# A change to a kernel

A Trainium2 kernel in raw Bass. Each change is traced through the code before it is run; then its result is given, and at the end why.

## The inputs

From the reference program:

~~~python
kernel_name = 'mk_recurrent_d2_jaxref_r8_63f2a5'
~~~

The reference program's inputs, by name, type and shape:

~~~text
L0_attn_x: float32 [2, 1024, 512]
L0_attn_Wq: float32 [512, 16, 32]
L0_attn_bq: float32 [16, 32]
L0_attn_Wk: float32 [512, 16, 8]
L0_attn_bk: float32 [16, 8]
L0_attn_Wv: float32 [512, 16, 8]
L0_attn_bv: float32 [16, 8]
L0_ffn_gate_w: float32 [513, 3]
L0_ffn_gate_b: float32 [3]
L0_ffn_w1: float32 [3, 512, 512]
L0_ffn_b1: float32 [3, 512]
L0_ffn_w2: float32 [3, 512, 512]
L0_ffn_b2: float32 [3, 512]
L1_attn_Wq: float32 [512, 512]
L1_attn_Wk: float32 [128, 512]
L1_attn_Wv: float32 [128, 512]
L1_attn_Wo: float32 [512, 512]
L1_ffn_qweight_gu: uint32 [64, 2752]
L1_ffn_qzeros_gu: uint32 [4, 344]
L1_ffn_scales_gu: float32 [4, 2752]
L1_ffn_g_idx_gu: int32 [512]
L1_ffn_qweight_down: uint32 [172, 512]
L1_ffn_qzeros_down: uint32 [10, 64]
L1_ffn_scales_down: float32 [10, 512]
L1_ffn_g_idx_down: int32 [1376]
~~~

## The kernel

This version passes the check below. Parts that the changes do not touch are left out, as marked.

~~~python
import math
from contextlib import ExitStack
import concourse.bass as bass
from concourse import mybir
F32 = mybir.dt.float32
F32R = mybir.dt.float32r
U32 = mybir.dt.uint32
I32 = mybir.dt.int32
ALU = mybir.AluOpType
ACT = mybir.ActivationFunctionType
AX = mybir.AxisListType
P = 128
B, T, E = 2, 1024, 512
TOKENS = B * T
TILES = TOKENS // P
CH = 512
CHUNKS = TOKENS // CH
TPC = CH // P
KT = E // P
D, H, HKV = 16, 32, 8
# ... lines 21 to 23 left out
QKV = 3 * D * HKV + EXPERTS + 1
# ... lines 25 to 34 left out
class Shared:
    def __init__(self, nc, ctx):
        self.ident = place(nc, "ident", [P, P], F32, 203.5)
        self.xb = place(nc, "xb1", [P, 2, TPC, E], F32, 0)
        self.wqkv = place(nc, "wqkv", [P, QKT // P, E], F32, 123.5)
        self.x1_stored, self.x_in, self.w_in = (ctx.enter_context(nc.semaphore("d_" + n)) for n in ("x1_stored", "xin0", "w_in"))
def layer0(nc, shared, x, Wq, bq, Wk, bk, Wv, bv, gate_w, gate_b, w1, b1, w2, b2, ident_d, strength_d, x1_d, next_qkv):
    with ExitStack() as ctx:
# ... lines 43 to 50 left out
        SL, UB, WB, AB = 2, 3, 3, 3
# ... lines 52 to 58 left out
        xb = [place(nc, "xb_first", [P, TPC, E], F32, 171.5), sb("xb_second", [P, TPC, E]), sb("xb_third", [P, TPC, E])]
        xth, xtl = sb("xth", [P, KT, CH], F32R), sb("xtl", [P, KT, CH], F32R)
# ... lines 61 to 71 left out
        sc, at = sb("sc", [P, D, D]), sb("at", [P, D, D])
        so = sb("so", [P, D, HKV])
        ident, ones = shared.ident, sb("ones", [P, P])
# ... lines 75 to 90 left out
        bank = ctx.enter_context(nc.psum_tensor("bank", [P, 8, 512], F32))
# ... lines 92 to 123 left out
        def piece(c):
            return (xb[0][:, :, :], xb[1][:, :, :], xb[2][:, :, :], moe[:, :, :])[c]
        def piece_in(c):
            return (xin[0], xin[1], xin[2], x3_in)[c]
        def turn_bank(t):
            return bank[:, (0, 2, 0, 3)[t]]
# ... lines 130 to 137 left out
        def _(sp):
            for c in range(2):
                sp.dma_start(xb[c][:, :, :], xv[:, c]).then_inc(xin[c], 16)
# ... lines 141 to 144 left out
            sp.dma_start(xb[2][:, :, :], xv[:, 2]).then_inc(xin[2], 16)
# ... lines 146 to 169 left out
            for c in range(CHUNKS):
                u = c % UB
                sp.wait_ge(x1_ready, (c + 1) * TPC)
                sp.dma_start(x1v[:, c], xb[u][:, :, :]).then_inc(xout[u], 16)
                if c == 0:
                    sp.wait_ge(xout[0], 16)
                    sp.dma_start(xb[0][:, :, :], xv[:, UB]).then_inc(xin[0], 16)
                    sp.wait_ge(w1_ready, 3)
                    weights(7, second[1])
                if c == 2:
                    sp.wait_ge(w1_ready, SL * B)
                    sp.dma_start(shared.xb[:, 0], x1v[:, 0]).then_inc(shared.x_in, 16)
# ... lines 182 to 189 left out
        def _(pool):
# ... lines 191 to 196 left out
            def scales(c):
                tiles = slice(c * TPC, c * TPC + TPC)
                pool.wait_ge(mean_done, c + 1)
                pool.tensor_scalar(veps[:, tiles], mean_var[:, tiles, 1], EPS, None, ALU.add)
                pool.drain()
                pool.tensor_tensor(rstd[:, tiles], veps[:, tiles], neg_half[:, tiles], ALU.pow)
                pool.drain()
                pool.tensor_tensor(nmr[:, tiles], nmean[:, tiles], rstd[:, tiles], ALU.mult).then_inc(rstd_done, 1)
# ... lines 205 to 224 left out
            scales(0)
            scales(1)
# ... lines 227 to 232 left out
            scales(2)
# ... lines 234 to 237 left out
            scales(3)
# ... lines 239 to 251 left out
        def _(act):
            act.dma_start(ident[:, :], ident_d).then_inc(ident_in, 16)
# ... lines 254 to 280 left out
            def normalize(c, t):
# ... lines 282 to 287 left out
                act.activation(xn[:, t % 2], xb[c % UB][:, t], ACT.Identity, bias=nmr[:, k:k + 1],
                               scale=rstd[:, k:k + 1]).then_inc(xn_ready, 1)
            def high_part_x(c, t):
# ... lines 291 to 293 left out
                act.activation(xth[:, :, t * P:t * P + P], turn_bank(t).rearrange("p (k q) -> p k q", k=KT),
# ... lines 295 to 302 left out
            def functions(c, m):
# ... lines 304 to 307 left out
                for i, f in enumerate((ACT.Tanh, (ACT.Silu, ACT.Gelu)[s])):
                    to = (t0[:, m % 2], bank[:, 2 + m % 2])[i]
                    mm = act.activation(to, bank[:, 2 + m % 2], f, bias=b1m[:, b, s, i, n:n + 1], scale=msk[:, b, s, i:i + 1])
                mm.then_inc(act_ready, 1)
# ... lines 312 to 386 left out
        def _(dve):
# ... lines 388 to 398 left out
            def low_part_x(c, t):
                dve.wait_ge(xth_ready, c * TPC + t + 1)
                dve.tensor_tensor(xtl[:, :, t * P:t * P + P], turn_bank(t).rearrange("p (k q) -> p k q", k=KT),
                                  xth[:, :, t * P:t * P + P].bitcast(F32), ALU.subtract).then_inc(xtl_ready, 1)
# ... lines 403 to 556 left out
            def finish(c, t):
# ... lines 558 to 562 left out
                dve.tensor_tensor(xb[c % UB][:, t], gate_bank(c, t), xb[c % UB][:, t], ALU.add).then_inc(x1_ready, 1)
            def second_biases():
                dve.wait_ge(small_in, 48)
                dve.tensor_tensor(em[:, :], ident[0:BR, 0:EXPERTS], ident[0:BR, 32:BR], ALU.add)
# ... lines 567 to 652 left out
        def _(pe):
            def turn(c, t):
# ... lines 655 to 660 left out
                for e in range(KT):
                    mm = pe.transpose(turn_bank(t)[:, e * P:e * P + P], xn[:, t % 2, e * P:e * P + P], ident[:, :])
                mm.then_inc(tp_ready, 1)
            def project(c):
                for t in range(TPC):
# ... lines 666 to 670 left out
                    for k in range(KT):
                        mm = three(pe, project_bank(t)[:, 0:QKV], xth[:, k, t * P:t * P + P], xtl[:, k, t * P:t * P + P],
                                   w3h[:, k], w3l[:, k], k == 0, k == KT - 1)
                    mm.then_inc(qkv_ps, 1)
# ... lines 675 to 680 left out
            def first_product(c, m):
# ... lines 682 to 688 left out
                for k in range(KT):
                    mm = three(pe, bank[:, 2 + m % 2], w1h[:, s, k, n * P:n * P + P], w1l[:, s, k, n * P:n * P + P],
                               xth[:, k], xtl[:, k], k == 0, k == KT - 1)
                mm.then_inc(f1_ps, 1)
            def second_product(c, m):
# ... lines 694 to 697 left out
                for t in range(TPC):
                    out = bank[:, 4 + t]
                    if n == 0:
                        if s > 0:
                            pe.wait_ge(moe_first, c * TPC + t + 1)
                        elif c > 0:
                            pe.wait_ge(moe_ready, (c - 1) * TPC + t + 1)
                        pe.matmul(out, b2on[:, c // 2, s], b2r[:, :], start=True, stop=False)
                    mm = three(pe, out, ah[:, g % AB, t * P:t * P + P], al[:, g % AB, t * P:t * P + P], w2h[:, s, n], w2l[:, s, n],
                               False, n == KT - 1)
                mm.then_inc(f2_step, 1)
# ... lines 709 to 754 left out
M_ROW = 2 * PART
STACKS = 3
# ... lines 757 to 769 left out
SPARE = 3
# ... lines 771 to 774 left out
    at = (c - TURN_MAXIMA) % NC
# ... lines 776 to 791 left out
def layer1(nc, shared, Wo, qw_gu, qz_gu, sc_gu, gi_gu, qw_d, qz_d, sc_d, gi_d, rotate_d, cos_d, sin_d, shift_d,
# ... lines 793 to 798 left out
    with ExitStack() as ctx:
# ... lines 800 to 804 left out
        xth, xtl = place(nc, "xth1", [P, KT, TOKENS], F32R, 48), place(nc, "xtl1", [P, KT, TOKENS], F32R, 80)
        hot_gu, hot_d = place(nc, "hot_gu", [2 * SG, E], F32R, 112), place(nc, "hot_d", [2 * SD, INTER], F32R, 114)
        sd, zd = place(nc, "sd", [2 * SD, E], F32R, 119.375), place(nc, "zd", [SD, E], F32R, 121.375)
        ident, wqkv = shared.ident, shared.wqkv
        lane_shift = place(nc, "lane_shift", [P, 1], U32, 123.375)
        OT = QKT // P
        ROT = OT - 1
# ... lines 812 to 814 left out
        xb = shared.xb
# ... lines 816 to 833 left out
        for i, at in enumerate((123.5, 147.5)):
# ... lines 835 to 847 left out
        kst = [place(nc, f"kst{u}", [P, 2, T], F32R, at) for u, at in enumerate((120, 136, 179.5))]
        vst = place(nc, "vst", [P, STACKS, QB, 2 * D], F32, 144)
        mx, mx_first = place(nc, "mx", [P, STACKS, 2, 2, QB], F32, 147), place(nc, "mx_first", [P, 2, 2, QB], F32, 147.375)
        prob, ctxt = place(nc, "prob", [P, 2, HG, CH], F32, 147.5), place(nc, "ctxt", [P, HALF, CH], F32, 163.5)
        rden = place(nc, "rden", [P, QPH, HG], F32, 167.5)
        ctx_sb = place(nc, "ctx_sb", [P, NG, QB, HG * D], F32, 48)
        wn = v_all[:, 0:KT * E // (QB * 2 * D)].rearrange("p n b d -> p (n b d)").rearrange("p (o e) -> p o e", o=KT)
        woh, wol = place(nc, "woh", [P, KT, E], F32R, 187.5), place(nc, "wol", [P, KT, E], F32R, 195.5)
        x1 = place(nc, "x1", [P, TILES, E], F32, 80)
        th, ct = place(nc, "th", [P, 2, E], F32, 128), place(nc, "ct", [P, 2, E], F32, 132)
        cth, ctl = place(nc, "cth", [P, 2, KT, P], F32R, 136), place(nc, "ctl", [P, 2, KT, P], F32R, 140)
        bank = ctx.enter_context(nc.psum_tensor("d_bank", [P, 8, 512], F32))
        spare = [bank[:, 0], bank[:, 1], bank[:, 7]]
        score_bank = [bank[:, 2:4], bank[:, 4:6]]
        sum_bank = bank[:, 6]
        w_in, rotate_in, table_in = shared.w_in, sem("rotate_in"), sem("table_in")
        s_in, s_made, s_out, idb_in = sem("s_in"), sem("s_made"), sem("s_out"), sem("idb_in")
        xin = [shared.x_in, sem("xin1")]
        q_out = [sem(f"q_out{u}") for u in range(HALVES)]
        w_tp, w_hi, w_lo = sem("w_tp"), sem("w_hi"), sem("w_lo")
        stats_done, rstd_done, xn_ready = sem("stats_done"), sem("rstd_done"), sem("xn_ready")
        tp_ready, xth_ready, xtl_ready = sem("tp_ready"), sem("xth_ready"), sem("xtl_ready")
        proj_ps, qf_ready, rot_ps, qc_ready, rope_ready = (sem(n) for n in ("proj_ps", "qf_ready", "rot_ps", "qc_ready", "rope_ready"))
        qh_ready, ql_ready, q_free, v_tp, v_ready = (sem(n) for n in ("qh_ready", "ql_ready", "q_free", "v_tp", "v_ready"))
        sz_in, qw_in2 = sem("sz_in"), sem("qw_in2")
        qw_in = [sem(f"qw_in{u}") for u in range(2)]
        hot_ready, row_ps, unpacked, w_ready = sem("hot_ready"), sem("row_ps"), sem("unpacked"), sem("w_ready")
        f1_ps, silu_ready, h_ready, hh_ready, hl_ready = (sem(n) for n in ("f1_ps", "silu_ready", "h_ready", "hh_ready", "hl_ready"))
        f2_tile, f2_ps, acc_ready = sem("f2_tile"), sem("f2_ps"), sem("acc_ready")
        const_in, cleared = sem("const_in"), sem("cleared")
        qk_in = [sem(f"qk_in{u}") for u in range(STACKS)]
        m_in = [sem(f"m_in{u}") for u in range(STACKS)]
        spare_ps, spare_free, mx_ready = (sem(n) for n in ("spare_ps", "spare_free", "mx_ready"))
        st_ps, exp_done, masked, av_done, vst_ready = (sem(n) for n in ("st_ps", "exp_done", "masked", "av_done", "vst_ready"))
        ctxt_ready, ctx_ready = sem("ctxt_ready"), sem("ctx_ready")
        wo_in, x_in = sem("wo_in"), sem("x_in")
        wo_tp, wo_hi, wo_lo = sem("wo_tp"), sem("wo_hi"), sem("wo_lo")
        ct_ready, ct_tp, cth_ready, ctl_ready, out_ps, out_ready = (
            sem(n) for n in ("ct_ready", "ct_tp", "cth_ready", "ctl_ready", "out_ps", "out_ready"))
        read_ps, th_ready, th_used = sem("read_ps"), sem("th_ready"), sem("th_used")
        y_out = [sem(f"y_out{u}") for u in range(2)]
# ... lines 889 to 896 stand in the diff
            return c * ROT + k
        def row_banks(s, b, n):
            if s == 0:
                return (0, 1) if (b, n) == (1, 1) else (6, 7)
            return 2 * (n % 2), 2 * (n % 2) + 1
        def piece_number(s, b, n):
            return b * 3 + (6 * s + n)
        PIECES = [(0, "gu"), (1, "gu"), (2, "down")]
        def tile(s, b, u, n):
            return (b * 2 + u) * len(STEPS[s]) + (CHUNKS * sum(len(STEPS[k]) for k in range(s)) + n)
        def slot(s, u, n):
            return n if len(STEPS[s]) == 2 else u
        def gate_slot(s, b, u, n):
            return slot(s, u, n) if s < LAST else 0 if isinstance(b, int) and b * 2 + u == 0 else 1
        def each_pair(eng, body):
            for s in range(LAST):
                with eng.Fori(0, CHUNKS // 2) as b:
                    body(s, b)
        def ahead_of(n):
            return min(2, NG - 1 - n)
        FULL = tasks(2)
        FIRST_USES = NI + 1 + EARLY
        assert len(FULL) % SPARE == 0
        def use(n, at):
            return n * len(FULL) + (FIRST_USES - 1 + at - (EARLY if ahead_of(n) == 0 else 0))
        def use_of(n, name):
            return use(n, [t for _, t, _ in tasks(ahead_of(n))].index(name))
        TAIL = use(NG - 1, len(tasks(0)))
        def spare_bank(number):
            return spare[number % 2 if number < NI else number % SPARE]
        def freed(number):
            return number - 1 if number < NI else number if number < NI + SPARE else number - SPARE + 1
        def todo(n, c):
            for at, (cc, task, s) in enumerate(tasks(ahead_of(n))):
                if cc == c and not (n == 0 and task == "turn the group before"):
                    yield use(n, at + (1 if n == 0 and c < HEAD else 0)), task, s
        def span(h, k):
            return max(0, k * P - h * CH)
        def diagonal(h, k):
            return k * P >= h * CH
        DIAG = 2 * sum(diagonal(*unit) for unit in UNITS)
# ... lines 938 to 944 left out
        def _(sp):
# ... lines 946 to 962 left out
            def scales(s):
                if s > 1:
                    sp.wait_ge(w_ready, 6 * (s - 1) + 1)
                tiles = STEPS[s]
                f0, w = tiles[0] * P, sum(FW[n] for n in tiles)
                for scr, dst in ((s_gu_scr, sz), (z_gu_scr, zz)):
                    sp.dma_start(dst[:, s % 2, :, 0:w].bitcast(F32), scr.rearrange("r (h f) -> r h f", h=2)[:, :, f0:f0 + w]).then_inc(sz_in, 16)
# ... lines 970 to 985 left out
            sp.dma_start(xb[:, 1], x1v[:, 1]).then_inc(xin[1], 16)
# ... lines 987 to 1000 left out
            def keep_small_arrays():
                sp.wait_ge(s_made, 1)
                sp.dma_start(gi_scr[0:E].rearrange("(p c) -> p c", p=P), idf[:, 0:IG]).then_inc(s_out, 16)
                sp.dma_start(gi_scr[E:].rearrange("(p c) -> p c", p=IR), idf[0:IR, IG:]).then_inc(s_out, 16)
                sp.wait_ge(s_out, 32)
                sp.wait_ge(w_lo, OT)
                sp.dma_start(idb, gi_scr.rearrange("(o k) -> o k", o=1).broadcast_to([2 * SD, E + INTER])).then_inc(idb_in, 16)
                spread = lambda a, n: a.rearrange("g f -> (g f)").rearrange("(p c) -> p c", p=n)
                sp.dma_start(spread(s_gu_scr[0:SG], P), sgh[:, :].bitcast(F32)).then_inc(s_out, 16)
                sp.dma_start(spread(s_gu_scr[SG:], P), sgl[:, :].bitcast(F32)).then_inc(s_out, 16)
                sp.dma_start(spread(z_gu_scr, ZR), zf[:, :]).then_inc(s_out, 16)
                sp.dma_start(sd[SD:].bitcast(F32), sdl[:, :].bitcast(F32)).then_inc(s_out, 16)
            def stored(r):
                sp.wait_ge(q_out[r % HALVES], (r // HALVES + 1) * 32)
                sp.sem_inc(q_free, 1)
            def reload(c):
                sp.wait_ge(tp_ready, c * TPC - TPC + 1)
                sp.dma_start(xb[:, c % 2], x1v[:, c]).then_inc(xin[c % 2], 16)
            heads = P // D
            sp.sem_inc(unpacked, 1)
            quants(0, 0, *PIECES[0])
            quants(0, 0, *PIECES[1])
            sp.wait_ge(shared.x1_stored, 32)
            reload(2)
            keep_small_arrays()
            sp.dma_start(mask[:, :], mask_d).then_inc(const_in, 16)
            sp.dma_start(fixed[:, :, :], fixed_d).then_inc(const_in, 16)
            for c in range(CHUNKS):
                b, u = c // 2, c % 2
                for m in range(ROT):
                    r = rope(c, m)
                    sp.wait_ge(ql_ready, r + 1)
                    if m < ROT - 1:
                        at = b * (HKV * G) + m * heads
                        dst = q_scr[at:at + heads]
                    else:
                        dst = k_scr[b * HKV:b * HKV + HKV]
                    for n, part in enumerate((qh, ql)):
                        sp.dma_start(dst[:, n, :, u * CH:u * CH + CH], part[:, r % HALVES].bitcast(F32)).then_inc(q_out[r % HALVES], 16)
                    if r >= HALVES - 1:
                        stored(r - HALVES + 1)
# ... lines 1042 to 1053 stand in the diff
                if s > 0:
                    scales(s + 1)
                with sp.Fori(0, CHUNKS // 2) as b:
                    for n, kind in PIECES:
                        quants(s + 1, b, n, kind)
            for n in range(STACKS):
                sp.wait_ge(cleared, n + 1)
                load(n)
            maxima(0)
            for n in range(NG - 1):
                maxima(n + 1)
                if n + STACKS < NG:
                    sp.wait_ge(st_ps, n * NC + NC)
                    load(n + STACKS)
                if n == NG // 2:
                    sp.wait_ge(vst_ready, NG // 2)
                    sp.dma_start(wn, Wo.rearrange("(o p) e -> p o e", p=P)).then_inc(wo_in, 16)
                if n >= NG // 2 and n < NG // 2 + CHUNKS:
                    c = n - NG // 2
                    sp.dma_start(x1[:, c * TPC:c * TPC + TPC], x1v[:, c]).then_inc(x_in, 16)
            for t in range(TILES):
                sp.wait_ge(out_ready, t + 1)
                sp.dma_start(outv[:, t], x1[:, t]).then_inc(y_out[t % 2], 16)
            for u in range(2):
                sp.wait_ge(y_out[u], 16 * (TILES // 2))
        @block.gpsimd
        def _(pool):
            def values(n):
                pool.tensor_copy(vst[:, n % STACKS].rearrange("p b d -> p (b d)"),
                                 v_all[:, n].rearrange("p b d -> p (b d)")).then_inc(vst_ready, 1)
            def context(t):
                if t >= 2:
                    pool.wait_ge(ct_tp, t - 1)
                b, qb = t // QB, t % QB
                pool.tensor_copy(ct[:, t % 2].rearrange("p (g d) -> p g d", g=HKV),
                                 ctx_sb[:, b * HKV:b * HKV + HKV, qb]).then_inc(ct_ready, 1)
            pool.sem_inc(qc_ready, 2)
            pool.memset(v_all[:, :, :, D:], 0.0)
            pool.memset(neg_half[:, :], -0.5)
            pool.drain()
            pool.memset(v_all[:, :, :, D:D + 1], 1.0)
            pool.drain()
            def scales(c):
                pool.wait_ge(stats_done, c + 1)
                pool.tensor_scalar(veps[:, :], mv[:, :, 1], EPS, None, ALU.add)
                pool.drain()
                pool.wait_ge(tp_ready, c * TPC + 1)
                pool.tensor_tensor(rstd[:, :], veps[:, :], neg_half[:, :], ALU.pow)
                pool.drain()
                pool.tensor_tensor(nmr[:, :], mv[:, :, 0], rstd[:, :], ALU.mult)
                pool.drain()
                pool.tensor_scalar(nmr[:, :], nmr[:, :], -1.0, None, ALU.mult).then_inc(rstd_done, 1)
            scales(0)
            pool.wait_ge(table_in, 32)
            for c in range(CHUNKS):
                u = c % 2
                if c + 1 < CHUNKS:
                    scales(c + 1)
                for m in range(ROT):
                    r = rope(c, m)
                    pool.wait_ge(qf_ready, c * OT + m + 3)
                    if r >= 2:
                        pool.wait_ge(ql_ready, r - 1)
                    pool.tensor_tensor(qc[:, r % 2], qf[:, m % 2], cos[:, u * CH:u * CH + CH], ALU.mult).then_inc(qc_ready, 1)
            pool.wait_ge(cleared, 1)
            values(0)
            for n in range(NG):
                for c in range(NC):
                    h, k = UNITS[c // 2]
                    if diagonal(h, k):
                        pool.wait_ge(exp_done, n * NC + c + 1)
                        p = prob[:, c // 2 % 2, c % 2 * 2:c % 2 * 2 + 2, span(h, k):span(h, k) + P]
                        pool.affine_select(out=p, in_=p, compare_op=ALU.is_ge, fill=0.0, base=0,
                                           pattern=[[0, 2], [1, P]], channel_multiplier=-1).then_inc(masked, 1)
                    if c == HEAD and n + 1 < NG:
                        if n > 0:
                            pool.wait_ge(av_done, n * NU)
                        values(n + 1)
                    if n == NG - 1 and c == HEAD + 1:
                        pool.wait_ge(st_ps, (NG - 1) * NC)
                        pool.wait_ge(ctx_ready, 2 * HKV)
                        context(0)
                        context(1)
            for t in range(2, TILES):
                if t == QB:
                    pool.wait_ge(ctx_ready, 2 * NG)
                context(t)
        @block.scalar
        def _(act):
            act.sem_inc(qf_ready, 2)
            def normalize(c, tiles):
                act.wait_ge(xin[c % 2], c // 2 * 16 + 16)
                act.wait_ge(rstd_done, c + 1)
                act.wait_ge(tp_ready, c * TPC + 1)
                for t in tiles:
                    act.activation(xb[:, c % 2, t], xb[:, c % 2, t], ACT.Identity, bias=nmr[:, t:t + 1],
                                   scale=rstd[:, t:t + 1]).then_inc(xn_ready, 1)
            def high_parts(c, tiles):
# ... lines 1152 to 1158 stand in the diff
                act.activation(wth[:, :, o * P:o * P + P], bank[:, 2 + o].rearrange("p (k q) -> p k q", k=KT),
                               ACT.Copy).then_inc(w_hi, 1)
            normalize(0, range(TPC))
            high_parts(0, range(TPC))
            def round_rope(r):
                act.wait_ge(rope_ready, r + 3)
                if r >= HALVES:
                    act.wait_ge(q_free, r - HALVES + 1)
                act.activation(qh[:, r % HALVES], qc[:, r % 2], ACT.Copy).then_inc(qh_ready, 1)
            for c in range(CHUNKS):
                for m in range(OT):
                    act.wait_ge(proj_ps, c * OT + m + 1)
                    if m == 1:
                        act.wait_ge(v_tp, c + 1)
                    else:
                        act.wait_ge(qc_ready, c * ROT + 2 + max(0, m - 1))
                        act.wait_ge(rot_ps, c * ROT + 2 + max(0, m - 1))
                    act.activation(qf[:, m % 2], bank[:, 2 + m % 2], ACT.Copy).then_inc(qf_ready, 1)
                    if m >= 1 and c * ROT + m >= 2:
                        round_rope(c * ROT + m - 2)
                    if c + 1 < CHUNKS:
                        if m in (0, 1):
                            normalize(c + 1, (2 * m, 2 * m + 1))
                        if m in (2, 4):
                            high_parts(c + 1, (m - 2, m - 1))
            round_rope(CHUNKS * ROT - 1)
            act.wait_ge(q_free, CHUNKS * ROT - 2)
            def body(s, b):
                for u in range(2):
                    for n in range(len(STEPS[s])):
                        k, v, rows = tile(s, b, u, n), slot(s, u, n), FW[STEPS[s][n]]
                        act.wait_ge(f1_ps, k + 1)
                        act.wait_ge(hl_ready, k + 1)
                        if s == 0 and n == 1:
                            act.wait_ge(q_free, CHUNKS * ROT - 1)
                        act.activation(hs[0:rows, v], bank[0:rows, 2 * gate_slot(s, b, u, n)], ACT.Silu).then_inc(silu_ready, 1)
                        act.wait_ge(h_ready, k + 3)
                        if n + 1 < len(STEPS[s]):
                            act.wait_ge(f2_tile, b * 2 + (s * CHUNKS + u + 1))
                        else:
                            before = b * 2 + u if s < LAST else max(0, b * 2 + u - 1)
                            act.wait_ge(f2_ps, before * TPC + (s * TILES + 1))
# ... lines 1201 to 1244 left out
        def _(dve):
# ... lines 1246 to 1282 left out
            def product(s, b, u, n, between=lambda: None):
# ... lines 1284 to 1288 left out
                if s == 0:
                    dve.wait_ge(q_free, CHUNKS * ROT)
# ... lines 1291 to 1312 left out
            def statistics(c):
                u = c % 2
                dve.wait_ge(xin[u], c // 2 * 16 + 16)
                dve.wait_ge(tp_ready, c * TPC + 1)
                for t in range(TPC):
                    dve.bn_stats(stats[:, t], xb[:, u, t])
                dve.drain()
                for t in range(TPC):
                    dve.bn_aggr(mv[:, t], stats[:, t])
                dve.drain().then_inc(stats_done, 1)
            def small_arrays():
                dve.wait_ge(s_in, 9 * 16)
                dve.tensor_copy(idf[:, 0:IG], idx[:, 0:IG])
                dve.tensor_copy(idf[0:IR, IG:], idx[0:IR, IG:])
                dve.tensor_copy(sgh[:, :], sg[:, :])
                dve.tensor_copy(sd[0:SD], sdn)
                for packed, out, rows in ((zg, zu, ZR), (zdp, zdu, SD)):
                    n = packed.shape[1]
                    dve.tensor_tensor(out[:, :, :], packed[:, :].rearrange("p (c o) -> p c o", o=1).broadcast_to([rows, n, PACK]),
                                      shift[0:rows, :].rearrange("p (o i) -> p o i", o=1).broadcast_to([rows, n, PACK]),
                                      ALU.logical_shift_right)
                dve.drain()
                dve.tensor_tensor(sgl[:, :], sg[:, :], sgh[:, :].bitcast(F32), ALU.subtract)
                dve.tensor_tensor(sdl[:, :], sdn, sd[0:SD].bitcast(F32), ALU.subtract)
                for out in (zu, zdu):
                    dve.tensor_scalar(out[:, :, :], out[:, :, :], 15, None, ALU.bitwise_and)
                groups = ((slice(0, P), slice(0, IG), SG), (slice(0, IR), slice(IG, IG + IC), SD))
                for rows, at, n in groups:
                    dve.tensor_scalar(neg[rows, at], idf[rows, at], 0.0, float(n), ALU.is_lt, ALU.mult)
                dve.drain()
                dve.tensor_scalar(zf[:, :], zu[:, :, :].rearrange("p c i -> p (c i)"), 1.0, None, ALU.add)
                dve.tensor_scalar(zd[:, :], zdu[:, :, :].rearrange("p c i -> p (c i)"), 1.0, None, ALU.add)
                for rows, at, n in groups:
                    dve.tensor_tensor(idf[rows, at], idf[rows, at], neg[rows, at], ALU.add)
                dve.drain()
                for rows, at, n in groups:
                    dve.tensor_scalar(idf[rows, at], idf[rows, at], 0.0, float(n - 1), ALU.max, ALU.min)
                dve.drain().then_inc(s_made, 1)
            def hot_groups():
                dve.wait_ge(idb_in, 16)
                dve.tensor_scalar(hot_gu[:, :], idb[0:2 * SG, 0:E], row[0:2 * SG, 0:1], None, ALU.is_equal)
                dve.tensor_scalar(hot_d[:, :], idb[:, E:], row[:, 1:2], None, ALU.is_equal)
            def low_parts(c, tiles):
# ... lines 1356 to 1362 stand in the diff
                dve.tensor_tensor(ql[:, r % HALVES], qc[:, r % 2], qh[:, r % HALVES].bitcast(F32), ALU.subtract).then_inc(ql_ready, 1)
            def values(c):
                dve.wait_ge(v_tp, c + 2)
                for t in range(TPC):
                    last = dve.tensor_copy(v_all[:, c // 2 * HKV:c // 2 * HKV + HKV, c % 2 * TPC + t, 0:D],
                                           value_bank(c)[:, t * P:t * P + P].rearrange("p (g d) -> p g d", d=D))
                last.then_inc(v_ready, 1)
            statistics(0)
            for o in range(OT):
                dve.wait_ge(w_hi, o + 1)
                dve.tensor_tensor(wtl[:, :, o * P:o * P + P], bank[:, 2 + o].rearrange("p (k q) -> p k q", k=KT),
                                  wth[:, :, o * P:o * P + P].bitcast(F32), ALU.subtract).then_inc(w_lo, 1)
            low_parts(0, range(TPC))
            dve.wait_ge(table_in, 32)
            for c in range(CHUNKS):
                u = c % 2
                if c + 1 < CHUNKS:
                    statistics(c + 1)
                if c == 0:
                    small_arrays()
                else:
                    values(c - 1)
                for m in range(ROT):
                    r = rope(c, m)
                    dve.wait_ge(rot_ps, r + 3)
                    dve.tensor_tensor(bank[:, 4 + r % 2], bank[:, 4 + r % 2], sin[:, u * CH:u * CH + CH], ALU.mult)
                    dve.drain()
                    dve.wait_ge(qc_ready, r + 3)
                    dve.tensor_tensor(qc[:, r % 2], bank[:, 4 + r % 2], qc[:, r % 2], ALU.add).then_inc(rope_ready, 1)
                    if r > 0:
                        low_rope(r - 1)
                    if c + 1 < CHUNKS and m in (1, 3):
                        low_parts(c + 1, (m - 1, m))
                    if (c, m) == (1, 0):
                        hot_groups()
                        dve.drain()
                        pick(0, 0)
                    if (c, m) in MADE:
                        n = MADE[c, m]
                        if n == 0:
                            dve.wait_ge(s_out, 96)
# ... lines 1404 to 1411 stand in the diff
            def clear(u):
                dve.tensor_copy(kst[u][:, :, :], fixed[:, :, :].broadcast_to([P, 2, T])).then_inc(cleared, 1)
            def item(n, s, number):
                u = n % STACKS
                h, q, at, w = ITEMS[s]
                sc = spare_bank(number)[:, 0:w]
                dve.wait_ge(spare_ps, number + 1)
                if at + w == (q + 1) * P:
                    dve.tensor_tensor_reduce(sc, sc, mask[:, CH - w:CH], 1.0, LEAST, ALU.add, ALU.max,
                                             mx[:, u, h % 2, h // 2, q:q + 1]).then_inc(spare_free, 1)
                else:
                    dve.tensor_reduce(mx_first[:, h % 2, h // 2, q:q + 1], sc, AX.X, ALU.max).then_inc(spare_free, 1)
                if s == NI - 1:
                    dve.drain()
                    more = mx[:, u, :, :, QPH:]
                    dve.tensor_tensor(more, more, mx_first[:, :, :, QPH:], ALU.max).then_inc(mx_ready, 1)
                    dve.drain()
            def items(first):
                for s in range(first, first + 2):
                    item(0, s, s)
            def maxima(n, number):
                dve.wait_ge(spare_ps, number + 1)
                dve.tensor_copy(mt[:, n % STACKS], spare_bank(number)[0:HG * QB, 0:P]).then_inc(spare_free, 1)
            def normalize(n, h, number):
                dve.drain()
                dve.wait_ge(spare_ps, number + 1)
                turned = spare_bank(number).rearrange("p (b h d) -> p b h d", h=HG, d=2 * D)
                dve.reciprocal(rden[:, :, :], turned[:, :, :, D])
                dve.drain()
                dve.tensor_tensor(ctx_sb[:, n, h * QPH:(h + 1) * QPH].rearrange("p b (h d) -> p b h d", d=D),
                                  turned[:, :, :, 0:D], rden[:, :, :].rearrange("p b (h o) -> p b h o", o=1).broadcast_to([P, QPH, HG, D]),
                                  ALU.mult).then_inc(spare_free, 1)
                dve.drain().then_inc(ctx_ready, 1)
            def turn_weights(o):
                dve.wait_ge(wo_hi, o + 1)
                dve.tensor_tensor(wol[:, :, o * P:o * P + P], k4(spare[o % SPARE]), woh[:, :, o * P:o * P + P].bitcast(F32),
                                  ALU.subtract).then_inc(wo_lo, 1)
            def low_part(t):
                dve.wait_ge(cth_ready, t + 1)
                dve.tensor_tensor(ctl[:, t % 2], k4(bank[:, t % 2]), cth[:, t % 2].bitcast(F32), ALU.subtract).then_inc(ctl_ready, 1)
            def finish(t):
                u, a, x = t % 2, acc[:, t], x1[:, t]
                dve.wait_ge(th_ready, t + 1)
# ... lines 1455 to 1482 left out
            for n in range(NG):
                for c in range(NC):
                    for number, task, s in todo(n, c):
                        if task == "items":
                            item(n + 1, s, number)
                        elif task == "early":
                            item(n + 2, s, number)
                        elif task == "turn maxima":
                            maxima(n + 1, number)
                        elif task == "turn half":
# ... lines 1493 to 1506 left out
        def _(pe):
# ... lines 1508 to 1526 left out
            def gate_up(s, b, u, n, between=lambda: None, beside=lambda i: None):
# ... lines 1528 to 1532 left out
                for h in range(2):
                    if h == 1:
                        between()
                    for c in range(KT):
                        mm = three(pe, bank[0:rows, 2 * v + h], wgh[s % 2][:, c, h, n * P:n * P + rows],
                                   wgl[s % 2][:, c, h, n * P:n * P + rows], xth[:, c, now], xtl[:, c, now], c == 0, c == KT - 1)
                        if h == 1 and c == KT - 1:
                            mm.then_inc(f1_ps, 1)
                        if c % 2 == 1:
                            beside(h * 2 + c // 2)
            def down(s, b, u, n, beside=lambda i: None):
                k, v, rows = tile(s, b, u, n), slot(s, u, n), FW[STEPS[s][n]]
                if n == 0:
                    pe.wait_ge(acc_ready, (b * 2 + u) * TPC + s * TILES + 1)
                pe.wait_ge(hl_ready, k + 3)
                last = n == len(STEPS[s]) - 1
                for t in range(TPC):
                    mm = three(pe, bank[:, 4 + t], hh[0:rows, v, t * P:t * P + P], hl[0:rows, v, t * P:t * P + P],
                               wdh[s % 2][0:rows, n], wdl[s % 2][0:rows, n], n == 0, last)
                    if last:
                        mm.then_inc(f2_ps, 1)
                    if t % 2 == 1:
                        beside(t // 2)
                if not last:
                    mm.then_inc(f2_tile, 1)
            def body(s, b):
                gate_up(s, b, 0, 0)
                def first_piece():
                    pe.wait_ge(h_ready, tile(s, b, 0, 0) + 3)
                    pe.wait_ge(sz_in, 32 * (s + 2))
                    piece(s + 1, b, *PIECES[0])
                gate_up(s, b, 0, 1, first_piece)
                down(s, b, 0, 0)
                pe.wait_ge(h_ready, tile(s, b, 0, 1) + 3)
                piece(s + 1, b, *PIECES[1])
                gate_up(s, b, 1, 0)
                down(s, b, 0, 1)
                pe.wait_ge(h_ready, tile(s, b, 1, 0) + 3)
                piece(s + 1, b, *PIECES[2])
                gate_up(s, b, 1, 1)
                down(s, b, 1, 0)
                down(s, b, 1, 1)
            pe.sem_inc(tp_ready, 1)
            pe.sem_inc(rot_ps, 2)
            pe.sem_inc(v_tp, 1)
            pe.wait_ge(w_in, 48)
            for o in range(OT):
                for k in range(KT):
                    mm = pe.transpose(bank[:, 2 + o, k * P:k * P + P], wqkv[:, o, k * P:k * P + P], ident[:, :])
                mm.then_inc(w_tp, 1)
# ... lines 1583 to 1594 stand in the diff
                pe.wait_ge(v_ready, c + 1)
                for t in range(TPC):
                    mm = pe.transpose(value_bank(c)[:, t * P:t * P + P], qf[:, (OT - 1) % 2, t * P:t * P + P], ident[:, :])
                mm.then_inc(v_tp, 1)
            turn_tokens(0, range(TPC))
            pe.wait_ge(w_lo, OT)
            pe.wait_ge(rotate_in, 16)
            for c in range(CHUNKS):
                tokens = slice(c * CH, c * CH + CH)
                pe.wait_ge(xtl_ready, c * TPC + TPC)
                for m in range(OT):
                    pe.wait_ge(qf_ready, c * OT + m + 1)
                    for k in range(KT):
                        mm = three(pe, bank[:, 2 + m % 2], wth[:, k, m * P:m * P + P], wtl[:, k, m * P:m * P + P],
                                   xth[:, k, tokens], xtl[:, k, tokens], k == 0, k == KT - 1)
                    mm.then_inc(proj_ps, 1)
                    if m == 0 and c > 0:
                        turn_values(c - 1)
                    if m >= 1:
                        r = rope(c, m - 1)
                        pe.wait_ge(qf_ready, c * OT + m + 2)
                        pe.wait_ge(rope_ready, r + 1)
                        pe.matmul(bank[:, 4 + r % 2], rotate[:, :], qf[:, (m - 1) % 2], start=True, stop=True).then_inc(rot_ps, 1)
                    if c + 1 < CHUNKS and m in (2, 4):
                        turn_tokens(c + 1, (m - 2, m - 1))
                    if (c, m) in ROWS:
                        n = ROWS[c, m]
                        if n == 0:
                            pe.wait_ge(sz_in, 32)
                        piece(0, n // 3, *PIECES[n % 3])
            turn_values(CHUNKS - 1)
            each_pair(pe, body)
            def item(n, s, number):
                u, turns = n % STACKS, n // STACKS
                h, q, at, w = ITEMS[s]
                if s == 0:
                    pe.wait_ge(qk_in[u], turns * LOADED + LOADED)
                if freed(number) > 0:
                    pe.wait_ge(spare_free, freed(number))
                pe.matmul(spare_bank(number)[:, 0:w], qst[u][0:M_ROW, h // 2, q * P:q * P + P],
                          kst[u][0:M_ROW, h % 2, at:at + w], start=True, stop=True).then_inc(spare_ps, 1)
            def items(first):
                if first == 0:
                    pe.wait_ge(h_ready, tile(LAST, 0, 0, 0) + 3)
                for s in range(first, first + 2):
                    item(0, s, s)
            def maxima(n, number):
                u = n % STACKS
                pe.wait_ge(spare_free, freed(number))
                pe.wait_ge(mx_ready, n + 1)
                pe.transpose(spare_bank(number)[0:HG * QB, 0:P], mx[:, u].rearrange("p a b c -> p (a b c)"), ident[:, :]).then_inc(spare_ps, 1)
            def scores(n, c):
                u, turns = n % STACKS, n // STACKS
                h, k = UNITS[c // 2]
                lo = span(h, k)
                if c == 0:
                    pe.wait_ge(m_in[u], turns * (16 * 2) + 16 * 2)
                if n * NC + c >= 2:
                    pe.wait_ge(exp_done, n * NC + c - 1)
                for hh_ in range(2):
                    mm = pe.matmul(score_bank[c % 2][:, hh_, lo:], kst[u][0:M_ROW + 2, hh_, k * P:k * P + P],
                                   qst[u][0:M_ROW + 2, c % 2, h * CH + lo:(h + 1) * CH], start=True, stop=True)
                mm.then_inc(st_ps, 1)
            def weighed(n, i):
                h, k = UNITS[i]
                last = [kk for hh_, kk in UNITS if hh_ == h][-1]
                pe.wait_ge(exp_done, n * NC + 2 * i + 2)
                if diagonal(h, k):
                    pe.wait_ge(masked, n * DIAG + 2 * sum(diagonal(*unit) for unit in UNITS[:i + 1]))
                if i == 0:
                    pe.wait_ge(vst_ready, n + 1)
                if k == 0 and n * HALF + h > 0:
                    pe.wait_ge(ctxt_ready, n * HALF + h)
                lo = span(h, k)
                for g in range(HG):
                    mm = pe.matmul(sum_bank[2 * D * g:2 * D * (g + 1), lo:], vst[:, n % STACKS, k], prob[:, i % 2, g, lo:],
                                   start=(k == 0), stop=(k == last))
                mm.then_inc(av_done, 1)
            def turn(n, h, number):
                pe.wait_ge(spare_free, freed(number))
                pe.wait_ge(ctxt_ready, n * HALF + h + 1)
                for b in range(QPH):
                    mm = pe.transpose(spare_bank(number)[:, b * P:b * P + P], ctxt[:, h, b * P:b * P + P], ident[:, :])
                mm.then_inc(spare_ps, 1)
            def turn_weights(o):
# ... lines 1680 to 1684 left out
                for k in range(KT):
                    mm = pe.transpose(spare[o % SPARE][:, k * P:k * P + P], wn[:, o, k * P:k * P + P], ident[:, :])
                mm.then_inc(wo_tp, 1)
            def turn_context(t):
# ... lines 1689 to 1693 left out
                for k in range(KT):
                    mm = pe.transpose(bank[:, t % 2, k * P:k * P + P], ct[:, t % 2, k * P:k * P + P], ident[:, :])
                mm.then_inc(ct_tp, 1)
            def project(t):
# ... lines 1698 to 1703 left out
                for k in range(KT):
                    mm = three(pe, bank[:, 2 + u], cth[:, u, k], ctl[:, u, k], woh[:, k], wol[:, k], k == 0, k == KT - 1)
                mm.then_inc(out_ps, 1)
# ... lines 1707 to 1722 left out
            def run(n, c, part):
                for number, task, s in part:
                    if task == "items":
                        item(n + 1, s, number)
                    elif task == "early":
                        item(n + 2, s, number)
                    elif task == "turn maxima":
                        maxima(n + 1, number)
                    elif task == "turn half":
# ... lines 1732 to 1734 left out
            for n in range(NG):
                for c in range(NC):
# ... lines 1737 to 1741 left out
                    elif c == 1 and n > 0:
# ... lines 1743 to 1811 left out
~~~

## The check

Each version is built for the chip and then run in the instruction-level simulator with its race detector on. The run must end, and the outputs must be finite and agree with the reference within bounds. A version can fail by a data race, a semaphore race, a deadlock, NaN or inf, wrong values, a read of memory that it has not written, or a refusal by the build. The simulator fills memory that was never written with NaN and refuses most reads of bytes that still belong to an earlier tile.

## Change 1, to the kernel above

~~~diff
--- before.py
+++ after.py
@@ -889,8 +889,8 @@
         MADE = {(1, 2): 0, (2, 0): 1, (2, 2): 2, (3, 0): 3, (3, 1): 4, (3, 2): 5}
         ROWS = {(1, 2): 0, (2, 1): 1, (2, 3): 2, (3, 1): 3, (3, 2): 4, (3, 3): 5}
         LOADS = {(1, 3): (2,), (2, 3): (3, 4), (3, 0): (5,)}
-        def turn_bank(t):
-            return bank[:, t % 2]
+        def turn_bank(c, t):
+            return bank[:, t if c == 0 else t % 2]
         def value_bank(c):
             return bank[:, 0 if c < CHUNKS - 1 else 2]
         def rope(c, k):
@@ -1042,12 +1042,12 @@
                     if c == 0 and m == 3:
                         sp.wait_ge(s_out, 96)
                         scales(0)
+                        scales(1)
                     if c == 1 and m == 0:
                         reload(3)
                     if (c, m) in LOADS:
                         for n in LOADS[c, m]:
                             quants(0, n // 3, *PIECES[n % 3])
-            scales(1)
             for r in range(CHUNKS * ROT - HALVES + 1, CHUNKS * ROT):
                 stored(r)
             for s in range(LAST):
@@ -1152,7 +1152,7 @@
                 for t in tiles:
                     at = (c * TPC + t) * P
                     act.wait_ge(tp_ready, c * TPC + t + 2)
-                    act.activation(xth[:, :, at:at + P], turn_bank(t).rearrange("p (k q) -> p k q", k=KT),
+                    act.activation(xth[:, :, at:at + P], turn_bank(c, t).rearrange("p (k q) -> p k q", k=KT),
                                    ACT.Copy).then_inc(xth_ready, 1)
             for o in range(OT):
                 act.wait_ge(w_tp, o + 1)
@@ -1356,7 +1356,7 @@
                 for t in tiles:
                     at = (c * TPC + t) * P
                     dve.wait_ge(xth_ready, c * TPC + t + 1)
-                    dve.tensor_tensor(xtl[:, :, at:at + P], turn_bank(t).rearrange("p (k q) -> p k q", k=KT),
+                    dve.tensor_tensor(xtl[:, :, at:at + P], turn_bank(c, t).rearrange("p (k q) -> p k q", k=KT),
                                       xth[:, :, at:at + P].bitcast(F32), ALU.subtract).then_inc(xtl_ready, 1)
             def low_rope(r):
                 dve.wait_ge(qh_ready, r + 1)
@@ -1404,8 +1404,8 @@
                         piece(0, n // 3, *PIECES[n % 3])
                         if n == 2:
                             pick(0, 1)
+            values(CHUNKS - 1)
             low_rope(CHUNKS * ROT - 1)
-            values(CHUNKS - 1)
             dve.drain().then_inc(h_ready, 1)
             dve.sem_inc(acc_ready, 1)
             each_pair(dve, body)
@@ -1583,12 +1583,14 @@
             def turn_tokens(c, tiles):
                 for t in tiles:
                     pe.wait_ge(xn_ready, c * TPC + t + 1)
-                    if t >= 2:
+                    if t >= 2 and c == 0:
+                        pe.wait_ge(w_lo, t - 1)
+                    elif t >= 2:
                         pe.wait_ge(xtl_ready, c * TPC + t - 1)
                     elif t == 0 and c > 1:
                         pe.wait_ge(v_ready, c)
                     for k in range(KT):
-                        mm = pe.transpose(turn_bank(t)[:, k * P:k * P + P], xb[:, c % 2, t, k * P:k * P + P], ident[:, :])
+                        mm = pe.transpose(turn_bank(c, t)[:, k * P:k * P + P], xb[:, c % 2, t, k * P:k * P + P], ident[:, :])
                     mm.then_inc(tp_ready, 1)
             def turn_values(c):
                 pe.wait_ge(qf_ready, c * OT + OT + 2)
~~~

### Trace

1. The diff, hunk by hunk.
   - Hunk 1: `turn_bank(c, t)` gives PSUM bank `t` for chunk 0 and `t % 2` otherwise. Chunk 0 now uses banks 0 to 3.
   - Hunk 2: on SP, `scales(1)` moves from after the chunk loop to directly behind `scales(0)` at `c == 0 and m == 3`. It touches slot 1 of `sz` and `zz`, and semaphore `sz_in`.
   - Hunk 3: the `xth` read on ACT follows the new bank.
   - Hunk 4: the `xtl` read on DVE follows the new bank.
   - Hunk 5: on DVE, `values(CHUNKS - 1)` now precedes `low_rope(CHUNKS * ROT - 1)`. It touches bank 2, `v_all`, `v_ready`, `ql`, `ql_ready`.
   - Hunk 6: `turn_tokens` for c = 0, t >= 2 waits `w_lo >= t - 1` instead of `xtl_ready`, and the transpose writes the new bank.

2. Hunks 1 and 6: does the transpose of chunk 0 land on weights not yet evacuated? The weight transposes write `bank[:, 2 + o]`. Token tile t = 2 writes bank 2, the bank of o = 0, and waits `w_lo >= 1`. Tile 3 writes bank 3, the bank of o = 1, and waits `w_lo >= 2`. DVE increments `w_lo` on the subtract that reads `bank[:, 2 + o]`, after `w_hi >= o + 1`, which ACT raises on its own read of that bank. Both readers have therefore finished. Tiles 0 and 1 use banks 0 and 1, which the weight transposes never touch. Closed by the `w_lo` wait.

3. Can the projection overwrite banks 2 and 3 too early? Projection m = 0 writes bank 2 and m = 1 writes bank 3. PE first executes `pe.wait_ge(xtl_ready, c * TPC + TPC)`, which is 4 for c = 0. `xtl_ready` for tile t follows `xth_ready >= t + 1`, so ACT and DVE have both read all four tiles. Closed.

4. Chunk 1 and later: `turn_tokens(1, (0, 1))` runs at c = 0, m = 2 with banks 0 and 1. Neither t = 0 (`c > 1` is false) nor t = 1 waits for the bank, but PE has already passed `xtl_ready >= 4`. For c = 1, t = 2 the `elif` waits `xtl_ready >= 5`, the release of tile 0 in bank 0, and t = 3 waits 6. For c = 2, t = 0 still reaches `v_ready >= 2`. The branch split loses no wait. Both consumers in hunks 3 and 4 pass the same `c`, so writer and readers agree on banks.

5. Could the new PE wait deadlock? PE finishes all weight transposes before `turn_tokens(0)`. ACT's `w_hi` loop needs only `w_tp`, and it precedes `normalize(0, ...)`. DVE's `w_lo` loop needs only `w_hi`, after `statistics(0)`, whose `tp_ready >= 1` is met by the PE's initial `sem_inc`. No edge returns to the PE wait.

6. Hunk 5: does `values(3)` before `low_rope(19)` form a cycle? The heads give 512 + 128 + 128 columns, so OT is 6 and ROT is 5, consistent with the `m in (2, 4)` and v placement. `values(3)` waits `v_tp >= 5`, raised by `turn_values(3)`, which needs `qf_ready >= 26`. ACT's initial 2 plus 24 copies reach 26 at c = 3, m = 5, before that iteration's `round_rope(18)`. That copy waits `qc_ready >= 21` and `rot_ps >= 21`; r = 18 satisfies them. The PE matmul for r = 19 waits `rope_ready >= 20`, and ACT's `r + 3` convention implies an initial 2, so r = 17 is enough. None of these needs `ql_ready` 20.

7. The other half: `round_rope(19)` waits `q_free >= 20 - HALVES`, which SP gives after r = 18, needing `ql_ready >= 19`. `low_rope(18)` supplies it inside the DVE loop at r = 19, before the swapped pair. `h_ready` is still raised by the drain after both calls, so later users of bank 2 that wait on it remain covered. The swap closes.

8. Hunk 2: are the sources of `scales(1)` stored in time? SP waits `s_out >= 96`, all six stores into the scratch arrays, before both calls. Sources are ready. The destination is slot `s % 2` = 1, distinct from slot 0. The placement of `sz` and `zz` is left out, so aliasing of slot 1 with live earlier data cannot be settled here.

9. The semaphore: do increments of both calls mix? Each `scales(s)` issues two DMAs, each with `.then_inc(sz_in, 16)`. For s = 1 the guard `if s > 1` is false, and the printed body has no other wait. After hunk 2 four DMAs stand behind each other on SP, able to raise `sz_in` to 64. PE, at (c, m) = (1, 2), n = 0, executes `pe.wait_ge(sz_in, 32)` and then reads slot 0 through `piece(0, ...)`. Can 32 be reached without all of `scales(0)`?

10. The Trainium skill's DMA page says completion is not FIFO per issuing engine, and that two DMAs in flight on one semaphore let a later one's early engine completions fill the count. So, for example, 16 + 12 from `scales(0)` plus 4 from `scales(1)` meets 32 with parts of the second array not landed. Being on the same queue does not put the increments of `scales(1)` behind all of those of `scales(0)`.

11. Was this ordered before? The old `scales(1)` followed an SP loop that waits `ql_ready >= r + 1` up to r = 19. DVE raises that after chunk 3, and DVE has by then made the pieces in `MADE`, up to (3, 2), which consume the PE's `piece(0, ...)` work. So PE had passed its wait for 32 before the third DMA was issued. The guard for s = 2 has another role: `w_ready >= 7` means that the pieces of step 0 exist, so slot 0 of `sz` and `zz` is free. After the change nothing orders PE's wait at (1, 2) before the `scales(1)` increments issued during chunk 0. SP's next waits stand after both calls and cannot separate them. Lines 970 to 985 are left out; the printed loop ends with the DMA and shows no wait.

12. Weighing. The bank move closes on `w_lo` and `xtl_ready`, and the swap closes on counts 26 and 19. The exposed fault is `sz_in >= 32` with 64 of increments outstanding, present on every schedule as an unordered wait. Stale reads of slot 0 depend on timing and are secondary. The forecast is that the race detector reports a semaphore race on `sz_in`.

Verdict before the run: it fails with a semaphore race (chance of passing: 10 in 100).

### Result

The version failed with a semaphore race.

~~~text
SemaphoreRace: PE (I-9823) waits for semaphore $189 d_sz_in >= 32, which can be met by SP (I-3057) (incremented it to 16), SP (I-3058) (incremented it to 32) and also by SP (I-3059) (incremented it to 48), SP (I-3060) (incremented it to 64): on hardware the wait may pass after either.
~~~

## Trying a fix

Steps 9 to 11 found it: I-3057 and I-3058 are the DMAs of `scales(0)`, I-3059 and I-3060 those of the hoisted `scales(1)`. A repair must order the latter after the counted 32; an SP wait between the calls does so and keeps the early load.

~~~diff
--- before.py
+++ after.py
@@ -1043,4 +1043,5 @@
                         sp.wait_ge(s_out, 96)
                         scales(0)
+                        sp.wait_ge(sz_in, 32)
                         scales(1)
                     if c == 1 and m == 0:
~~~

SP issues the increments to 48 and 64 only after the counted 32 has arrived, so PE's wait for 32 is safe wherever PE stands. The new wait needs only SP's two issued DMAs, so it closes no cycle. Later calls keep their `w_ready` guards. The remaining risk is slot 1 of `sz` and `zz`, whose placement is left out: an early write there may meet live data. A pass is likely. Chance of passing: 77 in 100.

The patched version passed the check.

The pass confirms the race on `sz_in` and that SP's wait for 32 cures it: the increments to 48 and 64 now follow the counted ones. The forecast's risk about slot 1 did not show in the simulator; the patched version was not run on a chip. The hoist stays. Given up is the overlap of the two calls' DMAs, and SP's later issues wait too. No other printed place needs the mend. The "must" of the try is too strict: increments ordered after PE's wait at `(1, 2)`, or a wait for 64 there, would also have removed the race.

## Why change 1 failed

A wait for a count is safe from an increment that it did not count, and that could help meet it in place of a counted one, only if that increment is ordered after the wait or after the counted ones. Before the change, SP's wait for `ql_ready` 20 gave that order: DVE raises it after `rot_ps` for r = 19, which PE issues after its wait at `(1, 2)`. On a chip PE may go on before all of slot 0's scales have landed; how often was not measured.

The trace in hindsight. Steps 9 to 11 decided it, and the message confirms their counts of 32 and 64. Step 8 has a false detail: it says "all six stores into the scratch arrays", but five go to scratch arrays and the sixth writes `sd[SD:]`; the sum 6 x 16 = 96 stands. Step 11's use of `MADE` rests on left-out lines of DVE's `piece`; printed `rot_ps` waits give the same order. Step 8's doubt about where slot 1 lies is answered, for the simulator, by the patched version, which keeps the moved `scales(1)`.

To carry over. When an instruction that increments a semaphore is moved earlier, list every wait on that semaphore and check, for each wait that does not count the moved increments, that they come after that wait or after the increments it counts; otherwise restore that order with a wait before the moved instruction, or let the wait count the moved increments too.
